# A change to a kernel

A Trainium2 kernel in raw Bass. Each change is traced through the code before it is run; then its result is given, and at the end why.

## The inputs

From the reference program:

~~~python
kernel_name = 'mk_decoder_postln_d2_seqx_r2_49fa31'
~~~

The reference program's inputs, by name, type and shape:

~~~text
x: float32 [2, 2048, 512]
ctx_1024: float32 [2, 77, 512]
L0_attn_A: float32 [512, 16, 16]
L0_attn_Bp: float32 [512, 16]
L0_attn_Cp: float32 [512, 16]
L0_attn_Dp: float32 [512]
L0_attn_Wg: float32 [512, 512]
L0_attn_bg: float32 [512]
L0_attn_gamma: float32 [512]
L0_attn_beta: float32 [512]
L0_xattn_Wk: float32 [512, 512]
L0_xattn_Wv: float32 [512, 512]
L0_xattn_bv: float32 [512]
L0_xattn_Wq: float32 [512, 512]
L0_xattn_bq: float32 [512]
L0_xattn_Wo: float32 [512, 512]
L0_xattn_bo: float32 [512]
L0_ffn_w_gate: float32 [1536, 512]
L0_ffn_w_up: float32 [1536, 512]
L0_ffn_w_down: float32 [512, 1536]
L1_attn_in_proj_w: float32 [2048, 512]
L1_attn_conv_w: float32 [1024, 1, 4]
L1_attn_conv_b: float32 [1024]
L1_attn_x_proj_w: float32 [33, 1024]
L1_attn_dt_proj_w: float32 [1024, 1]
L1_attn_dt_proj_b: float32 [1024]
L1_attn_A_log: float32 [16]
L1_attn_D: float32 [1024]
L1_attn_out_proj_w: float32 [512, 1024]
L1_attn_ln_g: float32 [1024]
L1_attn_ln_b: float32 [1024]
L1_xattn_Wq: float32 [512, 512]
L1_xattn_bq: float32 [512]
L1_xattn_Wk: float32 [512, 512]
L1_xattn_bk: float32 [512]
L1_xattn_Wv: float32 [512, 512]
L1_xattn_bv: float32 [512]
L1_xattn_Wo: float32 [512, 512]
L1_xattn_bo: float32 [512]
L1_ffn_rhs: float32 [512, 512]
~~~

## The kernel

This version passes the check below. Parts that the changes do not touch are left out, as marked.

~~~python
from contextlib import ExitStack
import numpy as np
import concourse.bass as bass
from concourse import mybir
ALU = mybir.AluOpType
ACT = mybir.ActivationFunctionType
AX = mybir.AxisListType
F32 = mybir.dt.float32
BF16 = mybir.dt.bfloat16
I16 = mybir.dt.int16
B, L, D = 2, 2048, 512
T = B * L
P = 128
KD = D // P
LC = 77
N0 = 16
CH = 8
G = D // CH
TAU = 16
# ... lines 20 to 23 left out
HID = 1536
HB_ = HID // P
MAGIC = 12582912.0
LV = 7
Q16 = 32767.0
TB = 512
# ... lines 30 to 35 left out
        engines = [nc.gpsimd, nc.vector, nc.scalar, nc.tensor, nc.sync]
        for i, sem in enumerate(self.sems):
# ... lines 38 to 43 left out
    def sb(self, name, shape, dt=F32):
        return self.ctx.enter_context(self.nc.sbuf_tensor(f"{self.stage}_{name}", shape, dt))
    def ps(self, name, shape, dt=F32):
        return self.ctx.enter_context(self.nc.psum_tensor(f"{self.stage}_{name}", shape, dt))
    def sem(self, name, free=0):
        self.sems.append(self.nc.alloc_semaphore(name=f"{self.stage}_{name}"))
        if free:
            self.free[self.sems[-1].name] = free
        return self.sems[-1]
# ... lines 53 to 57 left out
def front_stage(nc, x_t, wg_t, bg, xgp, ac_pk, b_pk, dp_pk, e0, mask, ident, keep, hp_d, ctx_t, cw, ffn_w, ffn_t):
# ... lines 59 to 66 left out
    WIDE = 128
    NC = B * LC
    WT = 12
    with ExitStack() as ctx:
# ... lines 71 to 75 left out
        acin, bin_, dp = s.sb("acin", [P, G, 17]), s.sb("bin", [P, G]), s.sb("dp", [P, G])
# ... lines 77 to 80 left out
        r1, r2 = r[:, :, :, 0:16], r[:, :, :, 16:16 + WIDE]
# ... lines 82 to 221 left out
        def _(pe):
# ... lines 223 to 234 left out
            def turn_weights(j, o):
                n = j // 3
                pe.wait_ge(f3, 1 + n + 1)
                for k in range(4):
                    cols = slice((j % 3 * 4 + k) * P, (j % 3 * 4 + k + 1) * P)
# ... lines 240 to 303 left out
        def _(act):
# ... lines 305 to 322 left out
            def store_weights(j, o):
# ... lines 324 to 329 left out
                if n < 8:
                    rows = dst[:, :, (n % 4 * 3 + q) * P:(n % 4 * 3 + q + 1) * P]
                else:
                    rows = dst[:, 4 * q:4 * q + 4, n % 4 * P:(n % 4 + 1) * P]
                act.dma_start(rows, wt[:, 4 * q:4 * q + 4]).then_inc(fst[q], 16)
# ... lines 335 to 380 left out
        def _(dve):
            dve.wait_ge(cst, 1 + 16 * 6)
            def product(t):
                nb, e = t // KD, t % KD
                p = nb // 2
                dve.wait_ge(gated, 1 + t + 1)
                dve.wait_ge(x_in[nb % 2], 1 + nb // 2 * 16 + 16)
                if p >= 2:
                    dve.wait_ge(stored, 1 + 16 * KD * (p - 1))
                o = xg[:, p % 2, e, :, nb % 2 * 32:(nb % 2 + 1) * 32]
                nc.vector.tensor_tensor(o, x[:, nb % 2, e].rearrange("p (j t) -> p t j", t=TAU),
                                        pg[:, t % 2].rearrange("p (j t) -> p t j", t=TAU), ALU.mult).then_inc(prod, 1)
            def evict(i, m, u):
# ... lines 394 to 397 left out
                if n:
                    nc.vector.tensor_copy(r1[:, u, :, 16 - 2 * n:16 - n], ps1[:, u, :, 0:n])
                    nc.vector.tensor_copy(r2[:, u, :, 16 + n:16 + 2 * n], ps2[:, u, :, 16:16 + n])
                if m == 4:
                    nc.vector.tensor_copy(r2[:, u, :, 32:33], ps2[:, u, :, 16:17])
                if m == HM:
                    nc.vector.scalar_tensor_tensor(out=h[:, groups(i, u)], in0=ps1[:, u, :, 0], scalar=e0s[:, 0:1], in1=dp[:, groups(i, u)],
# ... lines 405 to 407 left out
                nc.vector.tensor_copy(r2[:, u, :, 0:16], ps2[:, u, :, 0:16]).then_inc(ev[u], 1)
# ... lines 409 to 413 left out
            def quantise(n, part):
# ... lines 415 to 427 left out
                elif part == 3:
                    dve.wait_ge(f1, 1 + n + 1)
                    nc.vector.tensor_scalar(wf[:, b], wf[:, b], MAGIC, MAGIC, ALU.add, ALU.subtract).then_inc(f2, 1)
# ... lines 431 to 433 left out
            for c, (i, m, u) in enumerate(STEPS):
                if c >= NS:
                    evict(*STEPS[c - NS])
                    if c % EVERY == 1 and c > EVERY:
                        product(c // EVERY - 1)
# ... lines 439 to 443 left out
            product(TILES - 1)
def ssm_stage(nc, xgp, keep, hp_d, ygp):
# ... lines 446 to 450 left out
    with ExitStack() as ctx:
# ... lines 452 to 461 left out
        S = s.sb("S", [P, 2, GB, CW])
# ... lines 463 to 474 left out
        def groups(i, u):
            return slice((2 * i + u) * GB, (2 * i + u + 1) * GB)
# ... lines 477 to 615 left out
NU = 4
class Norms:
    def __init__(self, s, name, parts=1):
        self.parts = parts
        self.st = s.sb(name + "_st", [P, NU, parts, 6])
# ... lines 621 to 623 left out
        self.stats, self.seen, self.aggr, self.root, self.rstd = [
            s.sem(f"{name}_{n}") for n in ("stats", "seen", "aggr", "root", "rstd")]
    def mean_rstd(self, nc, dve, i):
        dve.wait_ge(self.stats, 1 + i * NU + NU)
        dve.sem_inc(self.seen)
        for u in range(NU):
            nc.vector.bn_aggr(self.mv[:, u], self.st[:, u]).then_inc(self.aggr, 1)
# ... lines 631 to 636 left out
    def apply(self, nc, out, src, u):
        return nc.vector.tensor_scalar(out, src, self.mv[:, u, 0:1], self.rs[:, u:u + 1], ALU.subtract, ALU.mult)
def attn0_stage(nc, ygp, x_d, gamma, beta, bo, ident, keep, x2_d, ffn_t, hand):
    SC = float(D) ** -0.5
    NB = T // P // NU
# ... lines 642 to 645 left out
    with ExitStack() as ctx:
# ... lines 647 to 659 left out
        r2, x2 = s.sb("r2", [P, 2, NU, D]), s.sb("x2", [P, NU, D])
        am, am1 = s.sb("am", [P, T // P]), s.sb("am1", [P, 1])
        amr, xsc = s.sb("amr", [1, 1]), s.sb("xsc", [P, 1])
        st, mv = s.sb("st", [P, 3, NU, 6]), s.sb("mv", [P, 3, NU, 2])
# ... lines 664 to 673 left out
        sc, mxo, nmo, ex, rpo, prn, ptr, pte, vo, res, x2ok, amo = [s.sem(n) for n in (
            "sc", "mxo", "nmo", "ex", "rpo", "prn", "ptr", "pte", "vo", "res", "x2ok", "amo")]
        stats, aggr, root, rstd, mrs = [s.sem(n) for n in ("stats", "aggr", "root", "rstd", "mrs")]
        s.start()
        block = ctx.enter_context(nc.Block())
        xr = x_d.rearrange("(b j t) d -> b t j d", b=B, t=TAU)
# ... lines 680 to 687 left out
        def used(it):
            k = norms(it)
            return slice(k[0], k[-1] + 1)
        @block.sync
        def _(sp):
# ... lines 693 to 695 left out
            def load_x(n):
                for u in range(NU):
                    sp.dma_start(x[:, n % 2, u], xr[n // PB, n % PB * NU + u]).then_inc(xin[n % 2], 16)
# ... lines 699 to 707 left out
            def load_weights(c):
                w, h = (1, 0)[c // 3], slice(c % 3 * TB, (c % 3 + 1) * TB)
# ... lines 710 to 749 left out
        def _(pe):
# ... lines 751 to 759 left out
            def turn_x1(m):
                pe.wait_ge(res, 1 + max(m - 1, 0) * NU)
# ... lines 762 to 768 left out
            def scores(m):
                pe.wait_ge(ex, 1 + m * NU)
                keys = slice(m // PB * LC, (m // PB + 1) * LC)
# ... lines 772 to 778 left out
            def attend(m):
# ... lines 780 to 785 left out
                for u in range(NU):
                    if u > 1:
                        pe.wait_ge(res, 1 + m * NU + u - 1)
# ... lines 789 to 809 left out
        def _(act):
            act.wait_ge(set_, 4)
            for it in range(ITS):
                n, c, m, d = batch(it, 0), batch(it, 2), batch(it, 3), batch(it, LAG[X2])
                if m is not None:
                    act.wait_ge(nmo, 1 + m + 1)
                    act.wait_ge(ptr, 1 + m)
                    for u in range(NU):
                        nc.scalar.activation(pr[:, u], sps[:, u * LC:(u + 1) * LC], ACT.Exp, bias=nm[:, u:u + 1], scale=SC, accum_out=sm[:, u:u + 1]).then_inc(ex, 1)
# ... lines 819 to 823 left out
                if it == ITS - 1:
                    for u in range(NU):
# ... lines 826 to 830 left out
                        nc.scalar.activation(x2[:, u], r2[:, d % 2, u], ACT.Identity, bias=mr[:, X2, u:u + 1], scale=rs[:, X2, u:u + 1]).then_inc(x2ok, 1)
# ... lines 832 to 841 left out
                if n is not None:
                    act.wait_ge(sums, 1 + max(n - 1, 0) * NU)
                    for u in range(NU):
                        nc.scalar.activation(a[:, n % 2, u], yps[:, u], ACT.Identity, bias=mr[:, A, u:u + 1], scale=rs[:, A, u:u + 1]).then_inc(aok, 1)
                if d is not None:
                    act.wait_ge(stored, 1 + d * NU * 16)
                    act.wait_ge(amo, 1 + d * NU)
                    for u in range(NU):
                        nc.scalar.activation(x2[:, u], r2[:, d % 2, u], ACT.Identity, bias=mr[:, X2, u:u + 1], scale=rs[:, X2, u:u + 1]).then_inc(x2ok, 1)
        @block.vector
        def _(dve):
            done = 0
            for it in range(ITS - 1):
# ... lines 855 to 860 left out
                if n is not None:
                    for u in range(NU):
                        dve.wait_ge(ytr, 1 + n * NU + u + 1)
                        nc.vector.bn_stats(st[:, A, u], yps[:, u]).then_inc(stats, 1)
                if b is not None:
# ... lines 866 to 869 left out
                    for u in range(NU):
                        dve.wait_ge(sums, 1 + b * NU + u + 1)
                        nc.vector.bn_stats(st[:, X1, u], a[:, b % 2, u]).then_inc(stats, 1)
                if d is not None:
                    for u in range(NU):
                        dve.wait_ge(res, 1 + d * NU + u + 1)
                        nc.vector.bn_stats(st[:, X2, u], r2[:, d % 2, u]).then_inc(stats, 1)
                for k in norms(it):
                    for u in range(NU):
                        done += 1
                        dve.wait_ge(stats, 1 + done)
                        nc.vector.bn_aggr(mv[:, k, u], st[:, k, u]).then_inc(aggr, 1)
# ... lines 882 to 895 left out
                if b is not None:
                    for u in range(NU):
                        nc.vector.tensor_scalar(x1[:, b % 4, u], a[:, b % 2, u], mv[:, X1, u, 0:1], rs[:, X1, u:u + 1],
                                                ALU.subtract, ALU.mult).then_inc(x1ok, 1)
                for u in range(NU):
                    if m is not None:
                        dve.wait_ge(vo, 1 + m * NU + u + 1)
                        nc.vector.tensor_tensor(r2[:, m % 2, u], big[:, u % 2], x1[:, m % 4, u], ALU.add).then_inc(res, 1)
# ... lines 904 to 906 left out
                    if m == NB - 1:
                        dve.wait_ge(res, 1 + m * NU + u + 1)
                        nc.vector.bn_stats(st[:, X2, u], r2[:, m % 2, u]).then_inc(stats, 1)
                        done += 1
                        dve.wait_ge(stats, 1 + done)
                        dve.wait_ge(root, 1 + it + 1)
                        nc.vector.bn_aggr(mv[:, X2, u], st[:, X2, u]).then_inc(aggr, 1)
# ... lines 914 to 936 left out
class Scale:
    def __init__(self, s, name, keep):
        self.c, self.r, self.t = [s.sb(f"{name}_{k}", [P, 1]) for k in "crt"]
        self.s, self.mul = keep
# ... lines 941 to 950 left out
    def dve_chain(self, nc, dve, unit=None):
# ... lines 952 to 956 left out
        nc.vector.reciprocal(self.mul, self.s).then_inc(self.chain, 1)
        dve.wait_ge(self.chain, 4)
        if unit is not None:
            nc.vector.tensor_scalar(self.mul, self.mul, unit, None, ALU.mult).then_inc(self.chain, 1)
            dve.wait_ge(self.chain, 5)
        nc.vector.sem_inc(self.ok)
CW_ = 2048
NT_ = HB_ * T // CW_
def ffn_stage(nc, R0, downT, ffn_t, hand, x2_d, up_d, gate_d, g2_d, x3_d):
    NB = T // TB
    NG = NB * HB_
    NO, NZ, NC_ = 6, 3, 6
    AHEAD, NPC = 5, 3
    HP = HB_ // NPC
    with ExitStack() as ctx:
        s = Scope(nc, ctx, "ff")
        idn, scx, R1, x = hand["idn"], hand["scx"], hand["w"], hand["x"]
        xs_s, xs_mul = scx[:, 0:1], scx[:, 1:2]
        gs, us, s2, os_ = [Scale(s, n, (scx[:, 2 * i:2 * i + 1], scx[:, 2 * i + 1:2 * i + 2])) for i, n in enumerate(("gs", "us", "s2", "os"), 1)]
# ... lines 976 to 981 stand in the diff
        z = s.sb("z", [P, NZ, CW_])
        ps = s.ps("ps", [P, 8, TB])
        nn = Norms(s, "nn")
        po = ps.rearrange("p (v b) t -> p v (b t)", v=2)
        xt = R0.rearrange("p (n k t) -> p n k t", k=KD, t=TB)
        gv = R1[:, KD * HID:KD * HID + 2 * CW_].rearrange("p (w t) -> p w t", w=2)
        upT, gateT = [R1[:, i * KD * HID:(i + 1) * KD * HID].rearrange("p (k h) -> p k h", k=KD) for i in range(2)]
# ... lines 989 to 998 stand in the diff
        dnl = s.sem("dnl")
        cgi, czi = [[s.sem(f"{n}{b}") for b in range(NC_)] for n in ("cgi", "czi")]
        dgi, dzi = [[s.sem(f"{n}{v}") for v in range(2)] for n in ("dgi", "dzi")]
        s.start()
        block = ctx.enter_context(nc.Block())
        xr, yr = [d.rearrange("(n a p) d -> n p a d", a=4, p=P) for d in (x2_d, x3_d)]
        gate_v, up_v, g2_v = [d.rearrange("(h p) (c t) -> h c p t", p=P, t=CW_) for d in (gate_d, up_d, g2_d)]
        up_b, g2_b = [d.rearrange("(h p) t -> p h t", p=P) for d in (up_d, g2_d)]
# ... lines 1007 to 1011 left out
        def rest():
            return range(first(NT_), 2 * NG)
        def source(m):
            return m % HB_, m // HB_
# ... lines 1016 to 1020 left out
        def held(m):
            return chained(m) >= NT_ - NZ
# ... lines 1023 to 1037 left out
        def _(sp):
            def load_x(n):
                sp.wait_ge(trd, 1 + n * KD)
                sp.dma_start(x[:], xr[n]).then_inc(xin, 16)
            def store_tile(t):
                n, h = t % NG // HB_, t % HB_
                dst = gate_d if t < NG else up_d
                sp.wait_ge(mxd, 1 + t + 1)
                sp.dma_start(dst[h * P:(h + 1) * P, n * TB:(n + 1) * TB], o[:, t % NO]).then_inc(st[t % NO], 16)
# ... lines 1047 to 1052 left out
            sp.dma_start(downT[:], ffn_t[2]).then_inc(dnl, 16)
            for n in range(NB):
                if n + 2 < NB:
                    load_x(n + 2)
                for h in range(HB_):
                    store_tile(n * HB_ + h)
            for r in range(NO):
                sp.wait_ge(st[r], 1 + NG // NO * 16)
# ... lines 1061 to 1075 left out
            def early_up(m, used):
                k = NG + 3 * HB_ + m
                sp.wait_ge(mm, 1 + used)
                sp.wait_ge(st[k % NO], 1 + (k // NO + 1) * 16)
                load_up(m)
            def block_done(n):
                return NG + (n + 1) * HB_
            for i in range(NT_):
# ... lines 1084 to 1102 left out
                if i + 3 < NT_:
# ... lines 1104 to 1107 left out
                    store_tile(j)
            early_g2(1, NG)
            early_up(1, NG)
            for t in rest():
                store_tile(t)
            early_g2(5, block_done(7))
            for r in range(NZ):
# ... lines 1115 to 1143 stand in the diff
            nc.gpsimd.memset(eps[:], EPS).then_inc(mset, 1)
            gs.pool_part(nc, pool)
            for i in range(NT_):
                pool.wait_ge(sg, 1 + i + 1)
                nc.gpsimd.tensor_scalar(z[:, i % NZ], z[:, i % NZ], 65536.0, MAGIC, ALU.mult, ALU.add).then_inc(b1, 1)
            s2.pool_part(nc, pool)
            us.pool_part(nc, pool)
            pool.wait_ge(us.ok, 2)
            def round_up(n):
# ... lines 1153 to 1162 stand in the diff
                for k in range(KD):
                    j = n * KD + k
                    pe.wait_ge(qb, 1 + (n + 2 if n else k // 2 + 1))
                    pe.wait_ge(tev, 1 + max(j - 1, 0))
                    for a in range(4):
                        last = nc.tensor.transpose(ps[:, j % 2, a * P:(a + 1) * P], x[:, a, k * P:(k + 1) * P], idn[:])
                    last.then_inc(trd, 1)
            def project(t):
                n, h = t % NG // HB_, t % HB_
# ... lines 1172 to 1179 left out
            for n in range(NB):
                for h in range(HB_):
                    project(n * HB_ + h)
# ... lines 1183 to 1185 left out
                project(t)
            pe.wait_ge(ev, 1 + 2 * NG)
            pe.wait_ge(dnl, 17)
            for p in range(NPC):
                pe.wait_ge(r2, 1 + p + 1)
                for u in range(NU):
                    for k in range(p * HP, (p + 1) * HP):
# ... lines 1193 to 1207 stand in the diff
            def copy_xt(n):
                for k in range(KD):
                    j = n * KD + k
                    act.wait_ge(trd, 1 + j + 1)
                    nc.scalar.copy(xt[:, n, k], ps[:, j % 2]).then_inc(tev, 1)
            def keep_tile(t):
                act.wait_ge(mm, 1 + t + 1)
                act.wait_ge(st[t % NO], 1 + t // NO * 16)
                nc.scalar.activation(o[:, t % NO], ps[:, 2 + t % 6], ACT.Copy, scale=xs_s).then_inc(ev, 1)
# ... lines 1217 to 1219 left out
            def sigmoid(i):
                act.wait_ge(a2, 1 + i + 1)
                act.wait_ge(gst[i % NZ], 1 + i // NZ * 16)
                nc.scalar.activation(z[:, i % NZ], chain(i), ACT.Sigmoid, scale=gs.s).then_inc(sg, 1)
            copy_xt(0)
            for n in range(NB):
                for h in range(HB_):
                    keep_tile(n * HB_ + h)
# ... lines 1228 to 1231 left out
            for i in range(NT_):
                t = tiles(i)
                keep_tile(t[0])
                if i + 1 < NT_:
                    less_magic(i + 1)
                keep_tile(t[1])
                if i + 1 < NT_:
# ... lines 1239 to 1241 left out
            def abs_gate(m):
                if held(m):
                    act.wait_ge(gst[chained(m) % NZ], 1 + NT_ // NZ * 16)
                else:
                    act.wait_ge(cgi[buf(m)], 1 + gates(m))
                nc.scalar.activation(whole(gate_at(m)), gate_at(m), ACT.Abs, scale=s2.mul).then_inc(c2, 1)
            def abs_up(m):
                act.wait_ge(czi[buf(m)], 1 + ups(m))
                nc.scalar.activation(whole(up_at(m)), up_at(m), ACT.Abs, scale=us.mul).then_inc(c4, 1)
            def less_magic_block(n):
                v = n % 2
                act.wait_ge(d1, 1 + n + 1)
                nc.scalar.activation(gd[v], gd[v], ACT.Identity, bias=magic[:]).then_inc(d2, 1)
# ... lines 1255 to 1257 left out
                    act.wait_ge(s2.ok, 2)
                if q >= 3:
                    abs_gate(q - 3)
            act.wait_ge(us.ok, 2)
            for m in range(NT_):
                if m >= AHEAD:
                    abs_gate(m)
# ... lines 1265 to 1276 stand in the diff
            def round_first():
                for h in range(2):
                    v = x[:, :, h * 2 * P:(h + 1) * 2 * P]
                    nc.vector.tensor_scalar(v, v, xs_mul, MAGIC, ALU.mult, ALU.add).then_inc(qa, 1)
                    dve.wait_ge(qa, 1 + h + 1)
                    nc.vector.tensor_scalar(v, v, MAGIC, None, ALU.subtract).then_inc(qb, 1)
            def round_x(n):
                dve.wait_ge(xin, 1 + n * 16)
                nc.vector.tensor_scalar(x[:], x[:], xs_mul, MAGIC, ALU.mult, ALU.add).then_inc(qa, 1)
                dve.wait_ge(qa, 1 + n + 2)
                nc.vector.tensor_scalar(x[:], x[:], MAGIC, None, ALU.subtract).then_inc(qb, 1)
# ... lines 1288 to 1291 left out
            def round_gate(i):
                dve.wait_ge(gin[i % 3], 1 + (i // 3 + 1) * 16)
                nc.vector.tensor_scalar(chain(i), chain(i), gs.mul, MAGIC, ALU.mult, ALU.add).then_inc(a1, 1)
            def round_sigmoid(i):
                dve.wait_ge(b1, 1 + i + 1)
                nc.vector.tensor_scalar(z[:, i % NZ], z[:, i % NZ], MAGIC, 65535.0, ALU.subtract, ALU.min).then_inc(b2, 1)
# ... lines 1298 to 1304 left out
            for n in range(NB):
                for h in range(HB_):
                    largest(n * HB_ + h)
# ... lines 1308 to 1313 left out
            for i in range(NT_):
                t = tiles(i)
                largest(t[0])
                if i + 1 < NT_:
# ... lines 1318 to 1325 left out
            def largest_o(m):
                dve.wait_ge(c2, 1 + m + 1)
                dve.wait_ge(c4, 1 + m + 1)
                if m > 1:
                    dve.wait_ge(cmx, 1 + m - 1)
                nc.vector.tensor_tensor_reduce(out=po[:, m % 2], in0=whole(up_at(m)), in1=whole(gate_at(m)), scale=1.0, scalar=0.0, op0=ALU.mult, op1=ALU.max,
                                               accum_out=amo[:, m:m + 1]).then_inc(cmx, 1)
            nc.vector.tensor_scalar(unit[:, 0:1], gs.s, 2.0 ** -16, None, ALU.mult).then_inc(un, 1)
            for q, t in enumerate(rest()):
                largest(t)
                if q == 0:
                    dve.wait_ge(un, 2)
                    dve.wait_ge(gm, 1 + NT_)
                    s2.dve_part(nc, dve, am2[:], unit[:, 0:1])
            dve.wait_ge(mxd, 1 + 2 * NG)
            us.dve_part(nc, dve, amu[:])
            dve.wait_ge(s2.ok, 2)
            dve.wait_ge(us.ok, 2)
            nc.vector.tensor_scalar(unit[:, 1:2], s2.s, us.s, None, ALU.mult).then_inc(un, 1)
            def round_g2_block(n):
# ... lines 1346 to 1377 stand in the diff
                    round_g2_block(0)
# ... lines 1379 to 1397 stand in the diff
    with ExitStack() as ctx:
        s = Scope(nc, ctx, "ffn")
        R, downT = s.sb("R", [P, KD * T]), s.sb("downT", [P, HB_, D])
        up_d, gate_d, g2_d = [dram(nc, f"ffn_{n}", [HID, T]) for n in ("up_d", "gate_d", "g2_d")]
        ffn_stage(nc, R, downT, ffn_t, hand, x2_d, up_d, gate_d, g2_d, x3_d)
DI = 1024
CB = DI // P
NS = 16
NX = 2 * NS + 1
def inner_stage(nc, x3_d, ident, win_t, conv_w, conv_b, xp_t, dtw, dtb, a_log, sel_b, keepA, flag, u_d, dt_d, w_d, xd_d, xt_d):
    NB = T // TB
    with ExitStack() as ctx:
# ... lines 1410 to 1433 left out
        ps = s.ps("ps", [P, 2, TB])
# ... lines 1435 to 1439 left out
        ln, ds, dtk, wk, xr_, umd, xst, xts = [s.sem(n) for n in ("ln", "ds", "dtk", "wk", "xr", "umd", "xst", "xts")]
# ... lines 1441 to 1447 left out
        xr = x3_d.rearrange("(n a p) d -> n p a d", a=4, p=P)
# ... lines 1449 to 1459 left out
        def _(sp):
            sp.dma_start(x[:], xr[0]).then_inc(xin, 16)
            sp.dma_start(idn[:], ident).then_inc(idl, 16)
            for h in range(2):
                cols = slice(h * DI // 2, (h + 1) * DI // 2)
                sp.dma_start(win[:, :, cols], win_t.rearrange("(k p) e -> p k e", p=P)[:, :, cols]).then_inc(wnl[h], 16)
            for t, v in ((cw, conv_w), (cb, conv_b), (al, a_log), (xp, xp_t), (wd, dtw), (bd, dtb), (isb, sel_b)):
                sp.dma_start(t[:], v).then_inc(cst, 16)
            for n in range(NB + 2):
                m, l = n - 1, n - 2
                cols, back, last = [slice(i * TB, (i + 1) * TB) for i in (n, m, l)]
                if n < NB:
                    sp.wait_ge(rev, 1 + n * RG + KD)
                    sp.dma_start(xt_v[:, :, cols], xt[:]).then_inc(xts, 16)
                    if n + 1 < NB:
                        sp.wait_ge(rmm, 1 + n * RG + KD)
                        sp.dma_start(x[:], xr[n + 1]).then_inc(xin, 16)
# ... lines 1477 to 1557 left out
        def _(act):
# ... lines 1559 to 1581 left out
            def exps(m, cs):
                act.wait_ge(pdm, 1 + m + 1)
                for c in cs:
                    act.wait_ge(pt1, 1 + max(m - 1, 0) * CB + (c + 1 if m else 0))
                    nc.scalar.activation(E[:, c], px[:], ACT.Abs, scale=wd[:, c:c + 1], bias=bd[:, c:c + 1]).then_inc(ab, 1)
                for c in cs:
                    act.wait_ge(wst[m % 2][c], 1 + m // 2 * 16)
                    nc.scalar.activation(V[:, m % 2, c], px[:], ACT.Relu, scale=wd[:, c:c + 1], bias=bd[:, c:c + 1]).then_inc(rl, 1)
                for c in cs:
                    act.wait_ge(ab, 1 + m * CB + c + 1)
                    nc.scalar.activation(E[:, c], E[:, c], ACT.Exp, scale=-1.0).then_inc(ex, 1)
# ... lines 1593 to 1641 left out
        def _(pool):
# ... lines 1643 to 1652 left out
            def lost(m, c):
                pool.wait_ge(*after(m, c, w1, w1v))
                nc.gpsimd.tensor_tensor(E[:, c], E[:, c], Wm[:, m % 2, c], ALU.subtract).then_inc(r0, 1)
# ... lines 1656 to 1681 left out
        def _(dve):
# ... lines 1683 to 1708 left out
            def largest_u(m, h):
                cs = slice(h * (CB // 2), (h + 1) * (CB // 2))
                dve.wait_ge(uok, 1 + m * CB + CB)
                nc.vector.tensor_reduce(mxu[:, m, cs], u[:, m % 2, cs], AX.X, ALU.max, apply_absolute_value=True).then_inc(umd, 1)
            def dts(m, cs):
                for c in cs:
# ... lines 1715 to 1717 left out
                    nc.vector.tensor_tensor(lb[:, i % LB], lb[:, i % LB], V[:, m % 2, c], ALU.add).then_inc(ds, 1)
                for c in cs:
                    i = m * CB + c
                    dve.wait_ge(ds, 1 + i + 1)
# ... lines 1722 to 1773 left out
            def softplus(m, c):
# ... lines 1775 to 1781 left out
                nc.vector.tensor_tensor(E[:, c], E[:, c], Wm[:, m % 2, c], ALU.subtract).then_inc(r0v, 1)
# ... lines 1783 to 1829 left out
TC = 1024
# ... lines 1831 to 1833 left out
def scan_stage(nc, keepA, flag, ident, win_t, dt_d, w_d, xd_d, xt_d, y_d, z_d):
# ... lines 1835 to 1844 left out
    with ExitStack() as ctx:
# ... lines 1846 to 1863 left out
        cst, f3, ex, db, sn, cd, yev, yst, zm, zev, zst, seen, crd, ctm, ctk, tc = [
            s.sem(n) for n in ("cst", "f3", "ex", "db", "sn", "cd", "yev", "yst", "zm", "zev", "zst", "seen", "crd", "ctm", "ctk", "tc")]
# ... lines 1866 to 1899 left out
        def added(k):
            j, n = divmod(k, NS)
            at = {m: (m + (LAG_PE if on_pe(m) else LAG_POOL if on_pool(m) else LAG_OWN), on_pe(m), on_pool(m)) for m in range(NS)}
            return j * NS + sum(at[m] <= at[n] for m in range(NS))
# ... lines 1904 to 1915 left out
        def _(sp):
            sp.dma_start(idn[:], ident).then_inc(cst, 16)
            def load_dt_w(j):
                i, c = divmod(j, CB)
                cols = slice(i * TC, (i + 1) * TC)
                sp.dma_start(dt[:, j % 2], dt_d[c * P:(c + 1) * P, cols]).then_inc(din[j % 2], 16)
                sp.dma_start(w[:, j % 2], w_d[c * P:(c + 1) * P, cols]).then_inc(din[j % 2], 16)
            def load_b_c(i, n):
                cols = slice(i * TC, (i + 1) * TC)
                sp.dma_start(Bm[:, n], xd_d[1 + n:2 + n, cols].partition_broadcast(P)).then_inc(bb[n], 16)
                if not on_pe(n):
                    sp.dma_start(Cm[:, ci(n)], xd_d[1 + NS + n:2 + NS + n, cols].partition_broadcast(P)).then_inc(cc[ci(n)], 16)
            def load_rows(i):
                sp.dma_start(cr[:], xd_d[1 + NS:1 + 2 * NS, i * TC:(i + 1) * TC]).then_inc(crd, 16)
# ... lines 1930 to 1935 left out
            load_rows(0)
# ... lines 1937 to 1942 left out
            for k in range(NU_):
# ... lines 1944 to 1949 left out
                if n == 0 and c == CB - 2 and i + 1 < NCH:
                    sp.wait_ge(ctm, 1 + (i + 1) * TQ)
                    load_rows(i + 1)
# ... lines 1953 to 1970 left out
        def _(pool):
# ... lines 1972 to 1979 left out
            def outputs(k):
# ... lines 1981 to 1983 left out
                pool.wait_ge(mm, 1 + NS + (added(same_z(k)) if same_z(k) >= 0 else 0))
# ... lines 1985 to 1990 left out
        def _(act):
            def decay(k):
# ... lines 1993 to 1997 left out
                nc.scalar.activation(A[:, k % 2], dt[:, j % 2], ACT.Exp, scale=keepA[:, n:n + 1]).then_inc(ex, 1)
# ... lines 1999 to 2013 left out
            def turn(k, h):
                i, _, n = place(k)
                act.wait_ge(te, 1 + 2 * NE + turned(k) * 2 + h + 1)
                if turned(k) > 1:
                    act.wait_ge(mm, 1 + NS + added(turned_before(k)))
                act.wait_ge(ctk, 1 + i + 1)
                for b in range(TQ // 2):
                    q = h * (TQ // 2) + b
                    nc.scalar.activation(hT[:, turned(k) % 2, q], tp[:, b * P:(b + 1) * P], ACT.Copy, scale=ct[:, i % 2, q, n:n + 1]).then_inc(tc, 1)
            def store(j):
                i, c = divmod(j, CB)
                act.wait_ge(mm, 1 + NS + (j + 1) * NS)
                act.wait_ge(yst, 1 + j * 16)
                nc.scalar.copy(yo[:], yp[:]).then_inc(yev, 1)
                act.wait_ge(yev, 1 + j + 1)
                act.dma_start(y_d[c * P:(c + 1) * P, i * TC:(i + 1) * TC], yo[:]).then_inc(yst, 16)
# ... lines 2030 to 2055 left out
        def _(pe):
            pe.wait_ge(cst, 17)
            def rows(i, k):
# ... lines 2059 to 2178 left out
def outer_stage(nc, ln_g, ln_b, skip, wout_t, y_d, u_d, z_d, x3_d, x4_d, hand, ident, wq, bq, bo):
    with ExitStack() as ctx:
# ... lines 2181 to 2192 left out
        nn = Norms(s, "nn")
# ... lines 2194 to 2196 left out
        q["res"] = s.sem("res", free=NU)
        s.start()
        block = ctx.enter_context(nc.Block())
        NB = T // TB
        yv, uv, zv = [d.rearrange("(c p) t -> p c t", p=P) for d in (y_d, u_d, z_d)]
        xr = x3_d.rearrange("(n a p) d -> n p a d", a=NU, p=P)
# ... lines 2203 to 2367 left out
        def _(dve):
# ... lines 2369 to 2388 left out
                    nc.vector.tensor_tensor(x[:, v, a], po[:, a], x[:, v, a], ALU.add).then_inc(q["res"], 1)
            def norm(m, v):
                for a in range(NU):
                    stats(m, v, a)
                nn.mean_rstd(nc, dve, m)
                apply(m, v)
            def stats(m, v, a):
                dve.wait_ge(q["res"], 1 + NU + m * NU + a + 1)
                nc.vector.bn_stats(nn.st[:, a, 0], x[:, v, a]).then_inc(nn.stats, 1)
            def apply(m, v):
                for a in range(NU):
                    dve.wait_ge(q["st"], 1 + m * 16)
                    nn.apply(nc, o[:, a], x[:, v, a], a).then_inc(q["ook"], 1)
# ... lines 2402 to 2421 left out
NH, HD = 16, 32
HB4 = P // HD
def final_stage(nc, x4_d, hand, wo_, rhs_t, keep, out_d):
    SC = 1.0 / float(np.sqrt(np.float32(HD)))
    HK = HB4 * LC
    NB = T // TB
    NX_ = 3
    with ExitStack() as ctx:
# ... lines 2430 to 2447 left out
        st, mv = s.sb("st", [P, 2, NU, 6]), s.sb("mv", [P, 2, NU, 2])
# ... lines 2449 to 2458 left out
        om, res, stats, aggr, root, rsd, x5ok, la, lb, lc, qa, qk = [s.sem(n) for n in (
# ... lines 2460 to 2466 left out
        xr = x4_d.rearrange("(n a p) d -> n p a d", a=NU, p=P)
# ... lines 2468 to 2704 left out
        def _(dve):
            dve.wait_ge(zero, 2)
            for g in range(HB4):
                rows = slice(g * HD, (g + 1) * HD)
# ... lines 2709 to 2893 left out
def build(nc, x_d, x_t, ctx_t, w, ident, mask, e0, sel, out_d):
    with ExitStack() as ctx:
        sb = lambda n, sh: ctx.enter_context(nc.sbuf_tensor("keep_" + n, sh, F32))
# ... lines 2897 to 2903 left out
        with ExitStack() as late:
            with ExitStack() as att:
# ... lines 2906 to 2914 left out
                hand = {n: late.enter_context(nc.sbuf_tensor("hand_" + n, sh, F32, side="right")) for n, sh in (
# ... lines 2916 to 2921 left out
        last = {n: sb("fi_" + n, sh) for n, sh in (("idn", [P, P]), ("wq", [P, KD, D]), ("bq", [P, KD]), ("bo", [P, D]), ("x", [P, 3, NU, D]))}
# ... lines 2923 to 2967 left out
~~~

## The check

Each version is built for the chip and then run in the instruction-level simulator with its race detector on. The run must end, and the outputs must be finite and agree with the reference within bounds. A version can fail by a data race, a semaphore race, a deadlock, NaN or inf, wrong values, a read of memory that it has not written, or a refusal by the build. The simulator fills memory that was never written with NaN and refuses most reads of bytes that still belong to an earlier tile.

## Change 1, to the kernel above

~~~diff
--- before.py
+++ after.py
@@ -976,6 +976,7 @@
         unit = s.sb("unit", [P, 2])
         amg, amu = s.sb("amg", [P, NG]), s.sb("amu", [P, NG])
         am2, amo = s.sb("am2", [P, NT_]), s.sb("amo", [P, NT_])
+        nos = s.sb("nos", [P, 1])
         magic, eps = s.sb("magic", [P, 1]), s.sb("eps", [P, 1])
         o = s.sb("o", [P, NO, TB])
         g = s.sb("g", [P, 2, CW_])
@@ -989,10 +990,16 @@
         xp = R0.rearrange("p (b w t) -> p b w t", b=4, w=2)
         zd, gd = [[r[:, i * HB_ * TB:(i + 1) * HB_ * TB].rearrange("p (h t) -> p h t", h=HB_) for r in (R1, R0)] for i in range(2)]
         y = o[:, 0:NU]
+        HD_, HK = D // 2, HB_ // 2
+        rows = [x[:], g[:, 0].rearrange("p (a d) -> p a d", a=4)]
+        osum = [[r[:, HB_ * TB + 4 * j * 3 * P:HB_ * TB + 4 * (j + 1) * 3 * P].rearrange("p (k w t) -> p k w t", k=HK, w=2) for j in range(4)] for r in (R1, R0)]
+        dsum = [z.rearrange("p v t -> p (v t)")[:, j * HK * HD_:(j + 1) * HK * HD_].rearrange("p (k c) -> p k c", k=HK) for j in range(4)]
+        dp_, ds_, dr_, dq_, xa, os4, dt4, ng = [s.sem(n) for n in ("dp", "ds", "dr", "dq", "xa", "os4", "dt4", "ng")]
+        rin = [s.sem("rin0"), s.sem("rin1")]
         xin, qa, qb, trd, tev, mm, ev, mxd, mset = [s.sem(n) for n in ("xin", "qa", "qb", "trd", "tev", "mm", "ev", "mxd", "mset")]
         a1, a2, sg, b1, b2, pr, gm, un = [s.sem(n) for n in ("a1", "a2", "sg", "b1", "b2", "pr", "gm", "un")]
         c2, c4, cmx = [s.sem(n) for n in ("c2", "c4", "cmx")]
-        d1, d2, d3, dpr, r1, r2, dmm, res, rin, yok, yst = [s.sem(n) for n in ("d1", "d2", "d3", "dpr", "r1", "r2", "dmm", "res", "rin", "yok", "yst")]
+        d1, d2, d3, dpr, r1, r2, dmm, res, yok, yst = [s.sem(n) for n in ("d1", "d2", "d3", "dpr", "r1", "r2", "dmm", "res", "yok", "yst")]
         st = [s.sem(f"st{n}") for n in range(NO)]
         gin = [s.sem(f"gin{n}") for n in range(3)]
         gst = [s.sem(f"gst{n}") for n in range(NZ)]
@@ -1115,29 +1122,38 @@
                 sp.wait_ge(gst[r], 1 + NT_ // NZ * 16)
             for r in range(NO):
                 sp.wait_ge(st[r], 1 + 2 * NG // NO * 16)
-            def load_block(n):
-                v, cols = n % 2, slice(n * TB, (n + 1) * TB)
-                sp.dma_start(gd[v], g2_b[:, :, cols]).then_inc(dgi[v], 16)
-                sp.dma_start(zd[v], up_b[:, :, cols]).then_inc(dzi[v], 16)
+            def load_block_g2(n):
+                sp.dma_start(gd[n % 2], g2_b[:, :, n * TB:(n + 1) * TB]).then_inc(dgi[n % 2], 16)
+            def load_block_up(n):
+                sp.dma_start(zd[n % 2], up_b[:, :, n * TB:(n + 1) * TB]).then_inc(dzi[n % 2], 16)
+            def load_rows(n):
+                sp.dma_start(rows[n % 2], xr[n]).then_inc(rin[n % 2], 16)
             for m in range(6, NT_):
                 sp.wait_ge(cmx, 1 + m - 4 + 1)
                 if not held(m):
                     load_g2(m)
                 load_up(m)
                 if m == NT_ - 5:
-                    load_block(0)
-            sp.dma_start(x[:], xr[0]).then_inc(rin, 16)
-            for n in range(1, NB):
-                if n == 1:
-                    sp.wait_ge(cmx, 1 + NT_)
-                if n > 1:
-                    sp.wait_ge(dmm, 1 + (n - 1) * NU)
-                load_block(n)
-                if n > 1:
-                    sp.wait_ge(yok, 1 + (n - 1) * NU)
-                    sp.dma_start(x[:], xr[n - 1]).then_inc(rin, 16)
-            sp.wait_ge(yok, 1 + (NB - 1) * NU)
-            sp.dma_start(x[:], xr[NB - 1]).then_inc(rin, 16)
+                    load_block_g2(0)
+                    load_block_up(0)
+            load_rows(0)
+            sp.wait_ge(cmx, 1 + NT_)
+            load_block_g2(1)
+            load_block_up(1)
+            load_rows(1)
+            sp.wait_ge(dmm, 1 + NU)
+            load_block_g2(2)
+            load_block_up(2)
+            sp.wait_ge(yok, 1 + NU)
+            load_rows(2)
+            for n in range(3, NB):
+                sp.wait_ge(dr_, 1 + n - 2)
+                sp.wait_ge(os4, 1 + 4 * (n - 2))
+                load_block_up(n)
+                sp.wait_ge(dq_, 1 + 2 * (n - 2))
+                load_block_g2(n)
+                sp.wait_ge(yok, 1 + (n - 1) * NU)
+                load_rows(n)
         @block.gpsimd
         def _(pool):
             nc.gpsimd.memset(magic[:], -MAGIC).then_inc(mset, 1)
@@ -1153,10 +1169,41 @@
                 v = n % 2
                 pool.wait_ge(dzi[v], 1 + (n // 2 + 1) * 16)
                 nc.gpsimd.tensor_scalar(zd[v], zd[v], us.mul, MAGIC, ALU.mult, ALU.add).then_inc(d3, 1)
+            def down_sums():
+                b11, b12 = downT[:, 0:HK, 0:HD_], downT[:, 0:HK, HD_:D]
+                b21, b22 = downT[:, HK:HB_, 0:HD_], downT[:, HK:HB_, HD_:D]
+                t1, t2, t3, t4 = dsum
+                pool.wait_ge(dnl, 17)
+                pool.wait_ge(cmx, 1 + NT_)
+                nc.gpsimd.tensor_tensor(t1, b12, b11, ALU.subtract).then_inc(dt4, 1)
+                nc.gpsimd.tensor_tensor(t3, b22, b12, ALU.subtract).then_inc(dt4, 1)
+                pool.wait_ge(dt4, 1 + 1)
+                nc.gpsimd.tensor_tensor(t2, b22, t1, ALU.subtract).then_inc(dt4, 1)
+                pool.wait_ge(dt4, 1 + 3)
+                nc.gpsimd.tensor_tensor(t4, t2, b21, ALU.subtract).then_inc(dt4, 1)
+            def row_sums(n):
+                v = zd[n % 2].rearrange("p k (w i t) -> p k w i t", w=2, i=2)
+                a11, a12 = v[:, 0:HK, :, 0], v[:, HK:HB_, :, 0]
+                a21, a22 = v[:, 0:HK, :, 1], v[:, HK:HB_, :, 1]
+                s1, s2_, s3, s4 = osum[n % 2]
+                c = 4 * (n - 1)
+                pool.wait_ge(r2, 1 + NPC + n)
+                nc.gpsimd.tensor_tensor(s1, a21, a22, ALU.add).then_inc(os4, 1)
+                pool.wait_ge(os4, 1 + c + 1)
+                nc.gpsimd.tensor_tensor(s2_, s1, a11, ALU.subtract).then_inc(os4, 1)
+                nc.gpsimd.tensor_tensor(s3, a11, a21, ALU.subtract).then_inc(os4, 1)
+                pool.wait_ge(os4, 1 + c + 2)
+                nc.gpsimd.tensor_tensor(s4, a12, s2_, ALU.subtract).then_inc(os4, 1)
             round_up(0)
             os_.pool_part(nc, pool)
-            for n in range(1, NB):
-                round_up(n)
+            round_up(1)
+            down_sums()
+            row_sums(1)
+            round_up(2)
+            for n in range(2, NB):
+                if n + 1 < NB:
+                    round_up(n + 1)
+                row_sums(n)
         @block.tensor
         def _(pe):
             def transposes(n):
@@ -1193,15 +1240,41 @@
                         last = nc.tensor.matmul(ps[:, u], zd[0][:, k, u * P:(u + 1) * P], downT[:, k], start=(k == 0), stop=(k == HB_ - 1))
                     if p == NPC - 1:
                         last.then_inc(dmm, 1)
+            def rows_of(n, i, j):
+                v = zd[n % 2].rearrange("p k (w i t) -> p k w i t", w=2, i=2)
+                return v[:, HK * j:HK * (j + 1), :, i]
+            def down_of(i, j):
+                return downT[:, HK * i:HK * (i + 1), HD_ * j:HD_ * (j + 1)]
+            def row_sum(n, j):
+                pe.wait_ge(os4, 1 + 4 * (n - 1) + j + 1)
+                return osum[n % 2][j]
+            def down_sum(j):
+                pe.wait_ge(dt4, 1 + 4)
+                return dsum[j]
+            def down(n, b, a, m, onto, done):
+                for w in range(2):
+                    for k in range(HK):
+                        last = nc.tensor.matmul(ps[:, n % 2 * NU + b, w * HD_:(w + 1) * HD_], a[:, k, w], m[:, k],
+                                                start=(w == 0 and k == 0 and not onto), stop=(w == 1 and k == HK - 1), skip_group_check=onto)
+                last.then_inc(done, 1)
+            def added(n, q):
+                pe.wait_ge(xa, 1 + 8 * (n - 1) + q)
             for n in range(1, NB):
-                v = n % 2
                 pe.wait_ge(r2, 1 + NPC + n)
-                for u in range(NU):
-                    if n > 1:
-                        pe.wait_ge(res, 1 + (n - 2) * NU + u + 1)
-                    for k in range(HB_):
-                        last = nc.tensor.matmul(ps[:, v * NU + u], zd[v][:, k, u * P:(u + 1) * P], downT[:, k], start=(k == 0), stop=(k == HB_ - 1))
-                    last.then_inc(dmm, 1)
+                if n == 2:
+                    pe.wait_ge(res, 1 + NU)
+                if n > 2:
+                    added(n - 2, 8)
+                down(n, 0, rows_of(n, 0, 0), down_of(0, 0), False, dp_)
+                down(n, 1, rows_of(n, 0, 1), down_of(1, 0), False, ds_)
+                down(n, 2, rows_of(n, 1, 1), down_sum(3), False, dr_)
+                added(n, 1)
+                down(n, 0, row_sum(n, 1), down_sum(1), True, dp_)
+                down(n, 3, row_sum(n, 0), down_sum(0), False, dq_)
+                added(n, 4)
+                down(n, 0, row_sum(n, 2), down_sum(2), True, dp_)
+                added(n, 5)
+                down(n, 3, row_sum(n, 3), down_of(1, 1), True, dq_)
         @block.scalar
         def _(act):
             act.wait_ge(mset, 3)
@@ -1265,12 +1338,13 @@
                 abs_up(m)
                 if m == NT_ - 5:
                     less_magic_block(0)
+            less_magic_block(1)
             for n in range(NB):
-                if n + 1 < NB:
-                    less_magic_block(n + 1)
                 nn.take_root(nc, act, n, eps[:])
                 act.wait_ge(yok, 1 + n * NU + NU)
                 act.dma_start(yr[n], y[:]).then_inc(yst, 16)
+                if n + 2 < NB:
+                    less_magic_block(n + 2)
             act.wait_ge(yst, 1 + NB * 16)
         @block.vector
         def _(dve):
@@ -1346,32 +1420,53 @@
                 v = n % 2
                 dve.wait_ge(dgi[v], 1 + (n // 2 + 1) * 16)
                 nc.vector.tensor_scalar(gd[v], gd[v], s2.mul, MAGIC, ALU.mult, ALU.add).then_inc(d1, 1)
-            def product(n, p=None):
-                v, o_ = n % 2, zd[n % 2] if p is None else zd[0][:, p * HP:(p + 1) * HP]
-                gq = gd[v] if p is None else gd[0][:, p * HP:(p + 1) * HP]
+            def product_part(n, p, parts):
+                k = slice(p * HB_ // parts, (p + 1) * HB_ // parts)
+                o_, gq = zd[n % 2][:, k], gd[n % 2][:, k]
                 dve.wait_ge(d2, 1 + n + 1)
                 dve.wait_ge(d3, 1 + n + 1)
                 nc.vector.scalar_tensor_tensor(out=o_, in0=o_, scalar=MAGIC, in1=gq, op0=ALU.subtract, op1=ALU.mult).then_inc(dpr, 1)
-            def round_o(n, p=None):
-                o_ = zd[n % 2] if p is None else zd[0][:, p * HP:(p + 1) * HP]
-                k = NPC + n if p is None else p + 1
-                dve.wait_ge(dpr, 1 + k)
+            def round_o_first(p):
+                o_ = zd[0][:, p * HP:(p + 1) * HP]
+                dve.wait_ge(dpr, 1 + p + 1)
                 nc.vector.tensor_scalar(o_, o_, os_.mul, MAGIC, ALU.mult, ALU.add).then_inc(r1, 1)
-                dve.wait_ge(r1, 1 + k)
+                dve.wait_ge(r1, 1 + p + 1)
                 nc.vector.tensor_scalar(o_, o_, MAGIC, None, ALU.subtract).then_inc(r2, 1)
-            def finish(n):
-                v = n % 2
-                dve.wait_ge(rin, 1 + n * 16 + 16)
-                for u in range(NU):
-                    dve.wait_ge(dmm, 1 + n * NU + u + 1)
-                    nc.vector.scalar_tensor_tensor(out=x[:, u], in0=ps[:, v * NU + u], scalar=os_.s, in1=x[:, u], op0=ALU.mult, op1=ALU.add).then_inc(res, 1)
-                for u in range(NU):
-                    dve.wait_ge(res, 1 + n * NU + u + 1)
-                    nc.vector.bn_stats(nn.st[:, u, 0], x[:, u]).then_inc(nn.stats, 1)
+            def scale_o(n):
+                dve.wait_ge(dpr, 1 + NPC + 2 * n)
+                nc.vector.tensor_scalar(zd[n % 2], zd[n % 2], os_.mul, MAGIC, ALU.mult, ALU.add).then_inc(r1, 1)
+            def round_o(n):
+                dve.wait_ge(r1, 1 + NPC + n)
+                nc.vector.tensor_scalar(zd[n % 2], zd[n % 2], MAGIC, None, ALU.subtract).then_inc(r2, 1)
+            def norm(n):
                 nn.mean_rstd(nc, dve, n)
                 for u in range(NU):
                     dve.wait_ge(yst, 1 + n * 16)
-                    nn.apply(nc, y[:, u], x[:, u], u).then_inc(yok, 1)
+                    nn.apply(nc, y[:, u], rows[n % 2][:, u], u).then_inc(yok, 1)
+            def finish_first():
+                dve.wait_ge(rin[0], 17)
+                for u in range(NU):
+                    dve.wait_ge(dmm, 1 + u + 1)
+                    nc.vector.scalar_tensor_tensor(out=x[:, u], in0=ps[:, u], scalar=os_.s, in1=x[:, u], op0=ALU.mult, op1=ALU.add).then_inc(res, 1)
+                for u in range(NU):
+                    dve.wait_ge(res, 1 + u + 1)
+                    nc.vector.bn_stats(nn.st[:, u, 0], x[:, u]).then_inc(nn.stats, 1)
+                norm(0)
+            def add_rows(n, q):
+                i, j, b, scale, sem, count = (
+                    (0, 0, 0, os_.s, dp_, 3 * n - 2), (0, 0, 1, os_.s, ds_, n), (1, 0, 2, nos[:], dr_, n), (0, 1, 0, os_.s, dp_, 3 * n - 1),
+                    (1, 1, 3, os_.s, dq_, 2 * n - 1), (1, 0, 0, os_.s, dp_, 3 * n), (1, 1, 0, os_.s, dp_, 3 * n), (0, 1, 3, os_.s, dq_, 2 * n))[q]
+                v = rows[n % 2].rearrange("p (w i) (j c) -> p w i j c", i=2, j=2)[:, :, i, j]
+                dve.wait_ge(sem, 1 + count)
+                dve.wait_ge(xa, 1 + 8 * (n - 1) + (0, 1, 0, 0, 0, 3, 5, 4)[q])
+                nc.vector.scalar_tensor_tensor(out=v, in0=ps[:, n % 2 * NU + b].rearrange("p (w c) -> p w c", w=2), scalar=scale, in1=v,
+                                               op0=ALU.mult, op1=ALU.add).then_inc(xa, 1)
+            def finish(n):
+                add_rows(n, 7)
+                for u in range(NU):
+                    dve.wait_ge(xa, 1 + 8 * n)
+                    nc.vector.bn_stats(nn.st[:, u, 0], rows[n % 2][:, u]).then_inc(nn.stats, 1)
+                norm(n)
             for m in range(NT_):
                 largest_o(m)
                 if m == NT_ - 5:
@@ -1379,19 +1474,44 @@
             dve.wait_ge(cmx, 1 + NT_)
             dve.wait_ge(un, 3)
             os_.dve_column(nc, dve, amo[:])
-            product(0, 0)
+            product_part(0, 0, NPC)
             os_.dve_part(nc, dve, None, unit[:, 1:2])
             dve.wait_ge(os_.ok, 2)
-            round_o(0, 0)
+            round_o_first(0)
             for p in range(1, NPC):
-                product(0, p)
-                round_o(0, p)
-            for n in range(NB):
-                if n + 1 < NB:
+                product_part(0, p, NPC)
+                round_o_first(p)
+            nc.vector.tensor_scalar(nos[:], os_.s, -1.0, None, ALU.mult).then_inc(ng, 1)
+            dve.wait_ge(ng, 2)
+            round_g2_block(1)
+            product_part(1, 0, 2)
+            product_part(1, 1, 2)
+            scale_o(1)
+            round_o(1)
+            finish_first()
+            for n in range(1, NB):
+                more = n + 1 < NB
+                if n > 1:
+                    finish(n - 1)
+                dve.wait_ge(rin[n % 2], 1 + (n // 2 + 1) * 16)
+                add_rows(n, 0)
+                if more:
                     round_g2_block(n + 1)
-                    product(n + 1)
+                add_rows(n, 1)
+                add_rows(n, 2)
+                if more:
+                    product_part(n + 1, 0, 2)
+                add_rows(n, 3)
+                if more:
+                    product_part(n + 1, 1, 2)
+                add_rows(n, 4)
+                if more:
+                    scale_o(n + 1)
+                add_rows(n, 5)
+                add_rows(n, 6)
+                if more:
                     round_o(n + 1)
-                finish(n)
+            finish(NB - 1)
 def dram(nc, name, shape, dt=F32):
     return nc.dram_tensor(name, shape, dt, kind="Internal").ap()
 def ffn_layer(nc, ffn_t, hand, x2_d, x3_d):
~~~

### Trace

1. Hunks in order.
- Allocation: `nos` [P,1].
- Views and semaphores: `rows` (x, `g[:, 0]`), `osum` (in R1/R0), `dsum` (in z), eight new semaphores, `rin` split in two.
- sync: block loads split into g2, up and rows, with new waits on `dmm`, `dr_`, `os4`, `dq_`, `yok`.
- gpsimd: `down_sums`, `row_sums`, new round order.
- tensor: seven half products per block n>=1 in banks `n%2*4 + b`.
- scalar: `less_magic_block(n+2)` moves after the store.
- vector: `product_part`, `scale_o`, `add_rows`, `finish`, a new main loop, `nos`.

2. Sizes. HB_=12, HK=6, HD_=256. One `osum` part is 4*3*128 = 1536 = 6*2*128 elements. Four parts span columns 6144 to 12288, inside R1 (at least 2*KD*HID = 12288, as upT/gateT show) and R0 (16384). One `dsum` part is 6*256 = 1536, and four fill z (3*2048) exactly. `g[:, 0]` holds 2048 = 4*512. `nos` adds 4 bytes.

3. Is the algebra right? Row sums: s1=a21+a22, s2=s1-a11, s3=a11-a21, s4=a12-s2. Weight sums: t1=b12-b11, t2=b22-t1, t3=b22-b12, t4=t2-b21; the unpack `t1, t2, t3, t4 = dsum` keeps the index order. Bank 0 holds a11*b11, then +s2*t2 (U2), then +s3*t3 (U3). Bank 1 is a12*b21, bank 2 is a22*t4, bank 3 is s1*t1, then +s4*b22.
The adds give C11 = q0+q1. C21 = U3 - a22*t4 (q2 with `nos`, q5). C12 = U2 + s1*t1 + s4*b22 (q3, q7). C22 = s1*t1 + U3 (q4, q6). These are the Winograd forms of the product.
`rows_of(n, i, j)` takes token half i and k half j. Token block u = 2w+i matches `(w i)` in the row view, and output columns w*256 hold j's 256 channels. Shapes agree: [128,128] stationary, [128,256] moving.

4. Written bits. `start` only at w=0, k=0: the Trainium skill's PSUM page says that clears the bits of the whole 2 KiB bank, so w=1, k=0 overwrites and later k accumulate. The `onto` groups never start, so they add onto set bits in both halves. DVE reads leave bits alone. `skip_group_check=onto` covers the reopened banks. For the fresh groups the second half lies in the same zero region and the group stops once, at its end. How the group check is written is not in the printed lines.

5. Bank ordering, n=1. PE waits `r2` >= 1+3+1, after every `largest_o` write to `po`, so banks 4-7 are free. Bank 0 is reused after `added(n, 1)`, which is q0; then after `added(n, 4)`, which covers q3. Bank 3 is reused after `added(n, 5)`, covering q4. q5 and q6 read U3 after dp_ 3n, with no later write until block n+2, which waits `added(n-2, 8)`; n=2 waits `res` >= 1+NU for block 0's banks. dp_ counts 3n-2, 3n-1, 3n and dq_ 2n-1, 2n match the issue order, and the TensorE page states that matmuls complete in program order. No collision.

6. Read-modify-write of rows. q1 waits xa offset 1 (q0), q5 waits 3 (q2), q6 waits 5 (q4), q7 waits 4 (q3). DVE order q0..q6, then q7 in `finish`, gives these positions. `bn_stats` waits 8n. All closed.

7. `osum[n%2]` is exactly `gd[n%2]`. Does a row sum overwrite g2 that is still needed? `row_sums(n)` waits `r2` >= 1+NPC+n, which follows both `product_part(n, ...)`. The next filler, `load_block_g2(n+2)`, waits `dq_` >= 1+2n, the last matmul of block n. For g2(2), `dmm` >= 1+NU covers block 0, which has no sums. Closed.

8. `zd` reuse. `load_block_up(n)` waits `dr_` >= 1+n-2 (the last PE group reading zd of n-2) and `os4` >= 1+4(n-2) (the Pool readers). Later products of n-2 read only osum, dsum and downT. Closed.

9. z and g reuse. `down_sums` waits `cmx` >= 1+NT_. Every sigmoid store out of z was awaited by the held `abs_gate` on `gst` before its c2, hence before cmx; the three held chunks cover three slots. `load_rows(1)` into `g[:, 0]` also follows cmx NT_. Which lines map `gate_at` and `up_at` is left out, but every consumer ends in a `largest_o`. Closed.

10. Pool chains. t2 waits dt4 2 (t1 done; t3 increments after it on the same FIFO engine), t4 waits 4. s2_ waits c+1, s4 waits c+2. PE waits j+1 for part j, and `1 + 4` for dsum. Operands are SBUF with at most three free dims, [P,6,2,128]; no PSUM on Pool. Legal.

11. DVE counts. dpr: NPC from block 0, then two a block; `scale_o(1)` waits 1+3+2. r1: 3+n. r2: 3+n. `nos` waits `ng` 2 from a start of 1, and its input os_.s follows `os_.ok`. No stale read.

12. Does the new order deadlock? Before the loop: `round_g2_block(1)` needs g2(1), loaded after cmx; ACT then runs `less_magic_block(1)`; Pool runs `round_up(1)` after `os_.pool_part`; `product_part(1, ...)` proceeds. `finish_first` needs block 0's dmm and `take_root(0)`.
Loop n=1: q0 needs only r2. `round_g2_block(2)` needs g2(2), after dmm. ACT's `less_magic_block(2)` follows yok of block 0, already given. `round_up(2)` on Pool follows `row_sums(1)`, whose r2 came from `round_o(1)`. No cycle.
Loop n=3: up(4) waits dr_ 2 and os4 8, with `row_sums(2)` earlier on Pool than `round_up(4)`; SP first passes yok 2*NU (block 1, from `finish(1)` in loop 2). g2(4) waits dq_ 4, reached once q4 of block 2 ran in loop 2. `less_magic_block(4)` follows yok of block 2, from `finish(2)` at the head of loop 3. q3 of block 3 needs `row_sums(3)`, behind `round_up(4)`, whose load is already free. Live.
Last, n=7: `more` is false on DVE, Pool skips `round_up(8)`, ACT stops at block 7, then `finish(7)`. Counts agree.

13. Semaphores with two DMAs: `rin[v]`, `dgi[v]`, `dzi[v]` get load n+2 only after block n consumed its predecessor (yok; dq_ through DVE; dr_/os4 through Pool). For n=2, rin[0] reaches 33 = 1+(2//2+1)*16. No ambiguous wait.

14. Precision: s sums stay near four times 32767, exact in fp32, and U terms round at fp32 level; the extra cancellation is small.

15. The riskiest access is `osum` laid over `gd`; `sp.wait_ge(dq_, 1 + 2 * (n - 2))` and the `r2` wait close it. Residual risk lies in the group check on half-bank groups and in left-out lines. The forecast is a pass.

Verdict before the run: it passes the check (chance of passing: 84 in 100).

### Result

The version passed the check. It also gave the right result on a Trainium2 chip.

## Why change 1 passed

A near version failed with a data race:

~~~text
RaceCondition: Single-core race (core 0)
WRITE(ffn_R) without proper synchronization with prior op READ(ffn_R) which is Pool instruction #457, but this WRITE is only synchronized with Pool instructions through #454. The current op is SDMA packets on HWDGE queue of SP (qSPDynamicHW) engines 0,1,2,3,4,5,6,7,8,9,10,11,12,13,14,15 (#542 on engine 0).
Prior Instruction I-9836 :  PL TensorTensor out=[dt.float32@ffn_R_set+9216:[[16384, 128], [1, 1536]]] in=[dt.float32@ffn_R_set:[[16384, 128], [256, 12], [1, 128]], dt.float32@ffn_R_set+128:[[16384, 128], [256, 12], [1, 128]]] op=AluOpType.subtract  update:S[ff_os4]++1
[cut]
~~~

From that version to this one:

~~~diff
--- before.py
+++ after.py
@@ -1149,4 +1149,5 @@
             for n in range(3, NB):
                 sp.wait_ge(dr_, 1 + n - 2)
+                sp.wait_ge(os4, 1 + 4 * (n - 2))
                 load_block_up(n)
                 sp.wait_ge(dq_, 1 + 2 * (n - 2))
~~~

The easiest break is the refill of `zd`. On odd blocks `zd[1]` is the first 6144 columns of R0. `row_sums(1)` reads it on Pool while `down` reads it on TensorE, and `load_block_up(3)` overwrites it.

The `dr_` wait covers the TensorE readers. The group that increments `dr_` uses `rows_of(n, 1, 1)` and `down_sum(3)`, so it waits on `r2` and `dt4` but not on `os4`. It can therefore finish before Pool's row sums.

The near version lacked only `sp.wait_ge(os4, 1 + 4 * (n - 2))`. Its message names a Pool subtract that writes ffn_R at 9216 = 6144 + 2*1536 and reads offsets 0 and 128. That is s3 = a11 - a21 of an odd block, likely block 1, against the SP load, likely `load_block_up(3)`. Pool was ordered only through #454, likely t4, the sum behind `dt4`. s3 is #457.

With the line, n=3 waits for 5: all four sums of block 1. The rule, that a write needs proper synchronization with every prior reader of the same bytes on another engine, comes from the message. The later `load_block_g2` is held by `dq_`, whose matmuls follow the row sums they use.

The trace in hindsight. The forecast was right. Step 8 decided it: it names `dr_` for TensorE and `os4` for "the Pool readers", exactly the line whose absence raced. Step 15 ranks `osum` over `gd` as riskiest; the near run shows `zd` was the tight place.

Step 12 is false in "q0 needs only r2". `add_rows(1, 0)` also stands behind `dve.wait_ge(rin[n % 2], ...)`, which needs 17 on `rin[1]` from `load_rows(1)`. That load follows `cmx`, so liveness holds.

Step 4 left the group check open, step 9 the left-out chunk maps, and step 14 guessed the rounding. The passing check settles these for this version, and the chip run gave the right result.

To carry over. When a change gives a reloaded buffer a second reader on another engine, check that the reload waits for that reader too, and that the first reader's semaphore does not merely look as if it covered both.
